# A change to a kernel

A Trainium2 kernel in raw Bass. Each change is traced through the code before it is run; then its result is given, and at the end why.

## The inputs

From the reference program:

~~~python
kernel_name = 'mk_seq_preln_d1_jaxref_r4_6cd3c4'
_drawn_inputs = setup_inputs
def setup_inputs(seed: int=0):
    np.random.seed(seed)
    _w = jnp.asarray
    def _L0_attn_setup():
        import jax, jax.numpy as jnp
        import numpy as np
        D_MODEL = 512
        N_QUERY = 4
        N_HEAD = 8
        D_HEAD = D_MODEL // (N_QUERY * N_HEAD)
        D_KV = D_HEAD * N_HEAD
        BATCH, SEQ = (2, 512)
        key = jax.random.key(seed)
        ks = jax.random.split(key, 5)
        w_scale = 1.0 / np.sqrt(D_MODEL).astype(np.float32)
        x = jax.random.normal(ks[0], (BATCH, SEQ, D_MODEL), jnp.float32)
        Wq = jax.random.normal(ks[1], (D_MODEL, D_MODEL), jnp.float32) * w_scale
        Wk = jax.random.normal(ks[2], (D_KV, D_MODEL), jnp.float32) * w_scale
        Wv = jax.random.normal(ks[3], (D_KV, D_MODEL), jnp.float32) * w_scale
        memory = jax.random.normal(ks[4], (D_KV, D_KV), jnp.float32) * 0.02
        memory_norm = jnp.ones((D_KV, 1), jnp.float32)
        memory_weight = jnp.ones((1,), jnp.float32)
        return dict(x=x, Wq=Wq, Wk=Wk, Wv=Wv, memory=memory, memory_norm=memory_norm, memory_weight=memory_weight)
    _L0_attn_in = _L0_attn_setup()
    def _L0_ffn_setup():
        import jax, jax.numpy as jnp
        import numpy as np
        _FP8_DTYPE = jnp.float8_e4m3fn
        _FP8_MAX = 448.0
        key = jax.random.key(seed)
        k_x, k_w = jax.random.split(key)
        B, S, IN, OUT = (2, 2048, 512, 512)
        x = jax.random.normal(k_x, (B, S, IN), dtype=jnp.float32)
        w_f32 = jax.random.normal(k_w, (OUT, IN), dtype=jnp.float32) * 0.02
        weight = w_f32.astype(_FP8_DTYPE)
        weight_scale = jnp.asarray(1.5, dtype=jnp.float32)
        input_scale = jnp.asarray(0.75, dtype=jnp.bfloat16)
        return {'x': x, 'weight': weight, 'weight_scale': weight_scale, 'input_scale': input_scale}
    _L0_ffn_in = _L0_ffn_setup()
    _d = {'L0_attn_x': _L0_attn_in['x'], 'L0_attn_Wq': _L0_attn_in['Wq'], 'L0_attn_Wk': _L0_attn_in['Wk'], 'L0_attn_Wv': _L0_attn_in['Wv'], 'L0_attn_memory': _L0_attn_in['memory'], 'L0_attn_memory_norm': _L0_attn_in['memory_norm'], 'L0_attn_memory_weight': _L0_attn_in['memory_weight'], 'L0_ffn_weight': _L0_ffn_in['weight'], 'L0_ffn_weight_scale': _L0_ffn_in['weight_scale'], 'L0_ffn_input_scale': _L0_ffn_in['input_scale']}
    _x0 = _d['L0_attn_x']
    _d['L0_attn_x'] = jax.random.normal(jax.random.fold_in(jax.random.key(seed), 1), (2, 2048, 512), dtype=_x0.dtype)
    del _x0
    return _d
def setup_inputs(seed=0):
    import zlib
    import numpy as np
    out = dict(_drawn_inputs(seed))
    spreads = {'L0_attn_memory_norm': (1.0, 0.2)}
    factors = {'L0_attn_Wk': 2.805, 'L0_attn_Wv': 2.705}
    for name, (base, spread) in spreads.items():
        noise = np.random.default_rng([zlib.crc32(name.encode()), seed]).standard_normal(out[name].shape)
        drawn = base * np.exp(spread * noise) if base else spread * noise
        out[name] = jnp.asarray(drawn.astype(out[name].dtype))
    for name, factor in factors.items():
        out[name] = (out[name] * factor).astype(out[name].dtype)
    return out
~~~

## The kernel

This version passes the check below. Parts that the changes do not touch are left out, as marked.

~~~python
from contextlib import ExitStack
import concourse.bass as bass
import numpy as np
from concourse import mybir
from concourse.alu_op_type import AluOpType as ALU
F32 = mybir.dt.float32
BF16 = mybir.dt.bfloat16
I32 = mybir.dt.int32
U8 = mybir.dt.uint8
ACT = mybir.ActivationFunctionType
AX = mybir.AxisListType
MAX_OVER_PARTITIONS = bass.bass_isa.ReduceOp.max
P = 128
BATCH, SEQ, DM = 2, 2048, 512
HEADS, QG, DH = 8, 4, 16
KV = HEADS * DH
CH = 512
CPB = SEQ // CH
NG = BATCH * CPB
TPC = CH // P
KT = DM // P
NT = NG * TPC
ST = SEQ // P
VW = 32
SPLIT = 3
Q_PART = (0, 0, 0, 1, 1, 2)
# ... lines 27 to 32 stand in the diff
FP8_MAX = 448.0
ONE_FREE, TWO_FREE, THREE_FREE = 1, 2, 3
# ... lines 35 to 42 left out
GUARD_LIMIT = 130.0 / (SCALE * GUARD_MARGIN)
# ... lines 44 to 55 stand in the diff
        def sem(name):
            return ctx.enter_context(nc.semaphore(name))
        ps = ctx.enter_context(nc.psum_tensor("ps", [P, 8, 512], F32))
        resid = sb("resid", [P, NT, DM], F32)
# ... lines 60 to 65 left out
        k_sum = sb("k_sum", [P, NG], F32)
# ... lines 67 to 72 left out
        q_st = sb("q_st", [P, 2, QG * CH], BF16)
        k_st = sb("k_st", [P, 2, SEQ], BF16)
# ... lines 75 to 80 left out
        xnT = pool[:, 0:4096].rearrange("p (a k s) -> p a k s", a=2, k=KT)
        xn = pool[:, 4096:6144].rearrange("p (t d) -> p t d", t=TPC)
        wqT = sb("wqT", [P, KT, DM], F32)
        wkT = sb("wkT", [P, KT, KV], F32)
        wvT = sb("wvT", [P, KT, KV], F32)
        mem_aug = sb("mem_aug", [P, KV + 1], F32)
# ... lines 87 to 97 stand in the diff
        w_val = sb("w_val", [P, KT, DM], BF16)
# ... lines 99 to 102 left out
        moments = sb("moments", [P, 2, TPC, 2], F32)
# ... lines 104 to 110 stand in the diff
        widest = sb("widest", [P, 1], F32)
        guard_rest = sb("guard_rest", [P, BATCH], F32)
        guard_parts = sb("guard_parts", [P, BATCH, SPLIT], F32)
        guard_bf = sb("guard_bf", [P, BATCH, SPLIT], BF16)
        ones_row = sb("ones_row", [P, CH], BF16)
        guard_rows = sb("guard_rows", [P, SPLIT, CH], BF16)
        wide = sb("wide", [P, 1], I32)
        row_max = sb("row_max", [P, QG * TPC], F32)
        gm_space = w_val[:, :, :].rearrange("p k o -> p (k o)")[0:QG * TPC, :]
# ... lines 120 to 133 stand in the diff
        last_ffn_tp = [ps[:, i, 0:CH // 2].bitcast(BF16) for i in range(2)]
        last_ffn = [ps[:, 2 + t, :] for t in range(TPC)]
# ... lines 136 to 154 left out
        xn_ready = sem("xn_ready")
# ... lines 156 to 170 stand in the diff
        v_tile_ready = sem("v_tile_ready")
        v_stored = [sem(f"v_stored{i}") for i in range(2)]
        am_ready = sem("am_ready")
        am_used = sem("am_used")
        n2_used = sem("n2_used")
        rnorm_ready = sem("rnorm_ready")
# ... lines 177 to 186 left out
        gm_loaded = sem("gm_loaded")
# ... lines 188 to 193 left out
        operands_loaded = [sem(f"operands_loaded{i}") for i in range(2)]
# ... lines 195 to 197 left out
        acc_read = sem("acc_read")
# ... lines 199 to 213 left out
        def _(sp):
            def load_x(c, par):
# ... lines 216 to 222 stand in the diff
            sp.sem_inc(gm_stored, 16)
# ... lines 224 to 226 left out
            def store_parts(c, it, last):
                for par in range(2):
                    if not last:
# ... lines 230 to 247 stand in the diff
                    if last and par == 0:
                        store_guard(0)
            def store_guard(b):
                sp.wait_ge(guard_rows_ready, (b + 1) * SPLIT)
# ... lines 252 to 256 left out
            def prefetch(o):
                if o < 2:
                    load_qk(o, 0, o, o, operands_loaded[o])
                elif o == 2:
                    sp.wait_ge(guard_stored, 16 * CPB * SPLIT)
                    for h in range(2):
                        load_guard(h, h, operands_loaded[h])
                elif o == 3:
                    for h in range(2):
                        load_v(0, h, h)
# ... lines 267 to 279 stand in the diff
            def v_src(b4, h):
                return v_aug[bass.ds(b4, CPB), h, :, :].rearrange("c p w -> p c w")
            def load_guard(n, par, done):
                sp.dma_start(q_st[ROWS:AUG, par, :], guard[bass.ds(n, 1), :, :].rearrange("a i s -> (a i) s"))\
                    .then_inc(done, 16)
            with sp.Fori(0, NG // 2 - 1) as it:
                store_parts(2 * it, it, False)
# ... lines 287 to 293 stand in the diff
            sp.wait_ge(wide_ready, 1)
# ... lines 295 to 301 stand in the diff
                        sp.wait_ge(gm_stored, 16 * n + 16)
                        load_qk(n, g, h, 0, gm_loaded)
                        sp.wait_ge(gm_split, n + 1)
                        sp.dma_start(guard[bass.ds(n, 1), :, :].rearrange("a i (u p) -> u (a i) p", p=P),
                                     gm_parts[:, :, :]).then_inc(gm_stored, 16)
                sp.wait_ge(gm_stored, 16 * (NG * HEADS + 1))
# ... lines 308 to 314 stand in the diff
                sp.wait_ge(pv_done, (n - 1) * ST)
# ... lines 316 to 321 stand in the diff
                sp.wait_ge(y_ready, (g + 1) * TPC + ONE_FREE)
                sp.dma_start(out_tiles[:, bass.ds(g * TPC, TPC), :], y_out[:, :, :]).then_inc(y_stored, 16)
            for h in range(HEADS):
# ... lines 325 to 331 left out
            for t in range(TPC):
                sp.wait_ge(y_ready, (NG - 1) * TPC + t + 1 + ONE_FREE)
                sp.dma_start(out_tiles[:, NT - TPC + t, :], y_out[:, t, :]).then_inc(y_stored, 16)
            sp.wait_ge(y_stored, 16 * (NG + TPC))
        @block.gpsimd
        def _(pool_e):
# ... lines 338 to 371 left out
            def chunk(c, par, last, first_guard=False):
                for o in range(QG + 1):
                    if o == 2 and not last:
                        pool_e.wait_ge(sq_ready, c * (QG + 1) + o)
                        rstd_of(c + 1, 1 - par)
                        pool_e.wait_ge(rstd_ready, c + 2)
                    i = c * (QG + 1) + o
                    slot = (par * (QG + 1) + o) % 2
                    if o == 3 and first_guard:
                        pool_e.wait_ge(sq_ready, i)
                        bound_roots(0)
                        pool_e.wait_ge(bound_root, 1)
                    pool_e.wait_ge(part1_ready, i + 1)
                    pool_e.wait_ge(n2_ready, i)
                    pool_e.tensor_tensor(sq[:, slot, :], parts[:, o, 0, :], parts[:, o, 0, :], ALU.mult)\
                        .then_inc(sq_ready, 1)
# ... lines 388 to 401 left out
            with pool_e.Fori(0, NG) as g:
                pool_e.wait_ge(f_moments, g + 1)
                pool_e.tensor_tensor(var_eps[:, :], moments[:, 0, :, 1], eps[:, :], ALU.add).then_inc(f_eps, 1)
# ... lines 405 to 408 left out
        def _(act):
            act.dma_start(resid[:, 0:TPC, :], x_tiles[:, 0:TPC, :]).then_inc(x_loaded[0], 16)
# ... lines 411 to 415 left out
            act.dma_start(s_raw[:, :], input_scale.partition_broadcast(P)).then_inc(small_loaded, 16)
# ... lines 417 to 424 stand in the diff
            act.activation(e_neg, mem_w, ACT.Exp, scale=-1.0).then_inc(e_neg_ready, 1)
            for j in range(KT + 2):
                act.wait_ge(w_turned, j + 1)
                if j < KT:
                    dst = wqT[:, j, :]
                else:
                    dst = (wkT, wvT)[j - KT][:, :, :].rearrange("p k o -> p (k o)")
                src = ps[:, j, :]
                act.activation(dst, src, ACT.Copy).then_inc(w_copied, 1)
            def copy_xnT(c, par, ks, first=False):
                if not first:
                    act.wait_ge(v_proj_ready, c)
# ... lines 437 to 465 stand in the diff
                act.activation(v_tiles[:, par, :, :, 0:DH], vp.rearrange("p (t h d) -> p h t d", t=TPC, h=HEADS),
                               ACT.Copy, scale=w_dot).then_inc(v_tile_ready, 1)
# ... lines 468 to 478 stand in the diff
                    j, q = divmod(strips[0], QG)
                    act.wait_ge(scores_ready, pair * (2 * UNITS) + v + 1)
                    act.activation(probs[:, j % PTILES, q * CH:(q + len(strips)) * CH],
                                   sc[v % SLOTS][:, 0:len(strips), :].rearrange("p a b -> p (a b)"), ACT.Exp,
                                   scale=SCALE).then_inc(probs_ready, 1)
# ... lines 484 to 488 left out
        def _(pe):
            pe.sem_inc(v_proj_ready, ONE_FREE)
            pe.wait_ge(consts_set, 6)
            pe.wait_ge(wq_loaded, 16)
            for j in range(KT + 2):
                if j == KT:
                    pe.wait_ge(wkv_loaded, 32)
                for a in range(KT):
                    src = wq_raw[:, a, j * P:j * P + P] if j < KT else wkv_raw[:, j - KT, a * P:a * P + P]
# ... lines 498 to 506 left out
            def norms(c, par, o):
                i = c * (QG + 1) + o
                pe.wait_ge(sq_ready, i + 1)
# ... lines 510 to 545 stand in the diff
                if first_guard:
                    pe.wait_ge(bound_in, 2)
                for t in range(TPC):
                    for k in range(KT):
                        last = pe.matmul(vp[:, t * P:t * P + P], xnT[:, par, k, t * P:t * P + P], wvT[:, k, :],
                                         start=(k == 0), stop=(k == KT - 1))
                last.then_inc(v_proj_ready, 1)
                norms(c, par, QG)
                if not last_chunk:
                    turn_xn(c + 1, range(KT // 2, KT))
            pe.wait_ge(w_copied, 2)
# ... lines 557 to 577 stand in the diff
                            last = pe.matmul(ps[:, c4, :], q_st[0:ROWS, 0, u * P:u * P + P],
                                             k_st[0:ROWS, 0, c4 * CH:c4 * CH + CH], start=True, stop=True)
# ... lines 580 to 586 stand in the diff
                    j, q = divmod(strip, QG)
                    for c in range(P // VW):
                        keys = j * P + c * VW
                        last = pe.matmul(sc[u % SLOTS][VW * c:VW * c + VW, x, :], k_st[0:AUG, par, keys:keys + VW],
# ... lines 591 to 600 left out
            def ffn_turn(tile):
                pe.wait_ge(xq_ready, tile + 1)
                pe.wait_ge(y_ready, tile + ONE_FREE)
# ... lines 604 to 609 left out
            def ffn_product(tile, k):
                if k == 0:
                    pe.wait_ge(xqT_ready, tile + 1)
                for c in range(P // VW):
                    last = pe.matmul(ffn_ps[VW * c:VW * c + VW, :], xqT[:, k, VW * c:VW * c + VW], wT_ffn[:, k, :],
# ... lines 615 to 627 stand in the diff
                    pe.wait_ge(dec, 8)
                    pe.wait_ge(acc_read, 1 + TWO_FREE)
# ... lines 630 to 632 left out
                last.then_inc(wf_turned, 1)
# ... lines 634 to 647 stand in the diff
                                    pe.wait_ge(y_ready, ffn + ONE_FREE)
# ... lines 649 to 657 stand in the diff
                            if u == FFN_TURN_AT:
                                pe.wait_ge(acc_read, n + TWO_FREE)
# ... lines 660 to 684 left out
            for t in range(0, TPC, 2):
                last_ffn_turn(t)
                last_ffn_turn(t + 1)
                last_ffn_product(t)
# ... lines 689 to 696 stand in the diff
            dve.sem_inc(gm_scores_used, ONE_FREE)
            dve.sem_inc(y_ready, ONE_FREE)
# ... lines 699 to 719 left out
            dve.tensor_scalar(one_plus, e_neg, 1.0, None, ALU.add).then_inc(scal, 1)
            dve.wait_ge(scal, 1)
            dve.reciprocal(w_mem, one_plus).then_inc(scal, 1)
            dve.wait_ge(scal, 2)
            dve.tensor_scalar(w_dot, w_mem, -1.0, 1.0, ALU.mult, ALU.add).then_inc(scal, 1)
            dve.tensor_scalar(mem_aug[:, 0:KV], mem_aug[:, 0:KV], w_mem, None, ALU.mult).then_inc(scal, 1)
            dve.tensor_copy(s_col, s_raw[:, :]).then_inc(scal, 1)
# ... lines 727 to 753 stand in the diff
                chunks, step = slice(b * CPB, (b + 1) * CPB), b * GUARD_STEPS
                dve.tensor_reduce(k_total[:, b:b + 1], k_sum[:, chunks], AX.X, ALU.add).then_inc(gd, 1)
                dve.tensor_reduce(bound[:, 0, b:b + 1], norm2[:, chunks, 0:QG], AX.XY, ALU.max).then_inc(gd, 1)
                dve.tensor_reduce(bound[:, 1, b:b + 1], norm2[:, chunks, QG], AX.X, ALU.max).then_inc(gd, 1)
                dve.wait_ge(gd, step + 1)
                dve.scalar_tensor_tensor(k_mean_sq[:, b:b + 1], k_total[:, b:b + 1], 1.0 / SEQ ** 2, k_total[:, b:b + 1],
                                         ALU.mult, ALU.mult).then_inc(k_mean_ready, 1)
                dve.wait_ge(gd, step + 3)
                dve.tensor_tensor(bound[:, 2, b:b + 1], bound[:, 0, b:b + 1], bound[:, 1, b:b + 1], ALU.mult).then_inc(bound_in, 1)
            def guard_products(b):
                dve.wait_ge(k_mean_norm, b + 1)
                dve.tensor_tensor(bound[:, 3, b:b + 1], bound[:, 0, b:b + 1], k_norm[b], ALU.mult).then_inc(bound_in, 1)
            def guard_value(b):
# ... lines 767 to 776 left out
                dve.tensor_tensor(guard_rest[:, b:b + 1], bound[:, 8, b:b + 1], guard_bf[:, b, 0:1], ALU.subtract).then_inc(gd, 1)
# ... lines 778 to 780 left out
                dve.tensor_tensor(guard_bf[:, b, 2:3], guard_rest[:, b:b + 1], guard_bf[:, b, 1:2], ALU.subtract).then_inc(gd, 1)
                dve.wait_ge(gd, step + 6)
                dve.tensor_copy(guard_parts[:, b, :], guard_bf[:, b, :]).then_inc(gd, 1)
            def fill_guard_rows(b):
# ... lines 785 to 787 left out
                else:
                    dve.wait_ge(guard_stored, 16 * CPB * SPLIT)
# ... lines 790 to 815 stand in the diff
                        elif o == 1:
                            guard_products(0)
                        elif o == 3:
                            guard_value(0)
# ... lines 820 to 839 stand in the diff
            dve.wait_ge(bound_all, 1)
            dve.tensor_reduce(widest[:, :], range_all[:, :], AX.X, ALU.max).then_inc(gd, 1)
# ... lines 842 to 846 left out
            with dve.If(bound_too_wide):
                with dve.Fori(0, NG * HEADS) as n:
                    for u in range(QG * TPC):
                        dve.wait_ge(gm_scores, n * (QG * TPC) + u + 1)
                        dve.tensor_reduce(row_max[:, u:u + 1], ps[:, 0:CPB, :], AX.XY, ALU.max).then_inc(gm_scores_used, 1)
                    dve.wait_ge(gm_turned, n + 1)
                    turned = ps[0:QG * TPC, 6, 0:P]
                    dve.tensor_scalar(gm_parts[:, 0, :], turned, -1.0, None, ALU.mult).then_inc(gm_step, 1)
# ... lines 855 to 859 left out
                    dve.wait_ge(gm_step, n * 3 + 3)
# ... lines 861 to 875 stand in the diff
            dve.wait_ge(dec, 1)
            dve.tensor_scalar(sign, mag, 128.0, 128.0, ALU.is_ge, ALU.mult).then_inc(dec, 1)
            dve.wait_ge(dec, 2)
            dve.tensor_tensor(mag, mag, sign, ALU.subtract).then_inc(dec, 1)
            dve.wait_ge(dec, 3)
            dve.tensor_scalar(mag.bitcast(I32), mag, 960.0, 2.0 ** 20, ALU.add, ALU.mult).then_inc(dec, 1)
            dve.wait_ge(dec, 4)
            dve.tensor_scalar(twice, mag, 2.0, -2.0 ** -6, ALU.mult, ALU.add).then_inc(dec, 1)
            dve.wait_ge(dec, 5)
            dve.tensor_tensor(mag, mag, twice, ALU.min).then_inc(dec, 1)
            dve.tensor_scalar(sign, sign, -2.0 / 128.0, 1.0, ALU.mult, ALU.add).then_inc(dec, 1)
            dve.wait_ge(dec, 7)
            dve.tensor_tensor(w_val[:, :, :], mag, sign, ALU.mult).then_inc(dec, 1)
# ... lines 889 to 944 left out
            def round_last_chunk(t0):
                g = NG - 1
                for stage in range(6):
                    for t in (t0, t0 + 1):
                        done = 5 * t0 + 2 * stage + t - t0
# ... lines 950 to 959 left out
                        elif stage == 3:
                            op = dve.tensor_scalar(big, big, 2.0 ** -6, 1.5 * 2.0 ** 20, ALU.max, ALU.mult)
                        elif stage == 4:
                            op = dve.tensor_tensor(x_s, x_s, big, ALU.add)
# ... lines 964 to 978 stand in the diff
                    add_head(g * HEADS + 2 * hp + 1, 1, g, 2 * hp + 1)
# ... lines 980 to 988 left out
def kernel(L0_attn_x, L0_attn_Wq, L0_attn_Wk, L0_attn_Wv, L0_attn_memory, L0_attn_memory_norm, L0_attn_memory_weight,
# ... lines 990 to 1008 left out
    q_aug = nc.dram_tensor("q_aug", (NG * HEADS, ROWS, QG * CH), BF16, kind="Internal").ap()
    k_aug = nc.dram_tensor("k_aug", (NG * HEADS, ROWS, CH), BF16, kind="Internal").ap()
# ... lines 1011 to 1015 left out
~~~

## The check

Each version is built for the chip and then run in the instruction-level simulator with its race detector on. The run must end, and the outputs must be finite and agree with the reference within bounds. A version can fail by a data race, a semaphore race, a deadlock, NaN or inf, wrong values, a read of memory that it has not written, or a refusal by the build. The simulator fills memory that was never written with NaN and refuses most reads of bytes that still belong to an earlier tile.

## Change 1, to the kernel above

~~~diff
--- before.py
+++ after.py
@@ -27,6 +27,8 @@
 K_PART = (0, 1, 2, 0, 1, 0)
 TERMS = len(Q_PART)
 ROWS = TERMS * DH
+QK_LOADS = TERMS + SPLIT
+HEAD_LOADS = QK_LOADS + 2
 AUG = ROWS + SPLIT
 SCALE = DH ** -0.5
 LN_EPS = 1e-5
@@ -44,12 +46,13 @@
 GUARD_OFFSET = 3.0 / SCALE
 FFN_TURN_AT = 9
 FFN_PRODUCT_AT = tuple(range(15, 15 + 4 * KT, 4))
-MEMORY_AT = 2
+MEMORY_AT = (11, 27)
 W_TURN_AT = 2 * ST - 4 * KT
 def attention_ffn(nc, x, Wq, Wk, Wv, memory, memory_norm, memory_weight, weight, weight_scale, input_scale, out,
                   q_aug, k_aug, v_aug, guard):
     x_tiles = x.rearrange("(t p) d -> p t d", p=P)
     out_tiles = out.rearrange("(t p) d -> p t d", p=P)
+    sigma_kept = nc.dram_tensor("sigma_kept", (NG * QG, P, CH), F32, kind="Internal").ap()
     with ExitStack() as ctx:
         def sb(name, shape, dt):
             return ctx.enter_context(nc.sbuf_tensor(name, shape, dt))
@@ -87,11 +90,12 @@
         parts = sb("parts", [P, QG + 1, SPLIT, CH], BF16)
         sq = sb("sq", [P, 2, CH], BF16)
         v_tiles = sb("v_tiles", [P, 2, HEADS, TPC, VW], F32)
-        work = sb("work", [P, 10, CH], F32)
-        p32, r32, neg, epos, relu = (work[:, 2 * i:2 * i + 2, :] for i in range(5))
+        work = sb("work", [P, 8, CH], F32)
+        neg, epos = work[:, 0:2, :], work[:, 2:4, :]
         y_out = sb("y_out", [P, TPC, DM], F32)
         wq_raw = y_out
         sigma = y_out
+        sigma_st = wqT[:, 0, :]
         wkv_raw = sb("wkv_raw", [P, 2, DM], F32)
         xq = wkv_raw[:, :, :].bitcast(BF16).rearrange("p a (b d) -> p (a b) d", b=2)
         w8 = sb("w8", [P, KT, DM], mybir.dt.float8e4)
@@ -104,7 +108,7 @@
         var_eps = sb("var_eps", [P, TPC], F32)
         rstd = sb("rstd", [P, 2, TPC], F32)
         rstd_s = sb("rstd_s", [P, TPC], F32)
-        rnorm = sb("rnorm", [P, 2, 2], F32)
+        rnorm = sb("rnorm", [P, 2], F32)
         norm2 = sb("norm2", [P, NG, QG + 1], F32)
         bound = sb("bound", [P, 9, BATCH], F32)
         range_all = sb("range_all", [P, BATCH], F32)
@@ -120,14 +124,13 @@
         gm_rest = gm_space[:, 0:2 * P].bitcast(F32)
         gm_parts = gm_space[:, 2 * P:2 * P + SPLIT * P].rearrange("p (i s) -> p i s", i=SPLIT)
         tp = [ps[:, i, :] for i in (0, 1)]
-        pj = [ps[:, i, :] for i in (2, 3)]
+        pj = [ps[:, i, :] for i in (2, 3, 5, 6)]
         vp = ps[:, 4, :]
-        am = ps[:, 5:7, 0:2 * (KV + 1)].rearrange("p a (b c) -> p a b c", b=2)
         n2 = ps[:, 7, :]
         k_norm = (vp[:, 0:1], n2[:, 0:1])
-        last_am = ps[:, 7, 0:2 * (KV + 1)].rearrange("p (b c) -> p b c", b=2)
         sc = [ps[:, UNIT * i:UNIT * i + UNIT, :] for i in range(SLOTS)]
         acc = [ps[:, i, :] for i in (6, 7)]
+        am = acc[1][:, 0:2 * (KV + 1)].rearrange("p (b c) -> p b c", b=2)
         ffn_ps = acc[0]
         ffn_turned = acc[0].rearrange("p (k s) -> p k s", k=KT)
         ffn_tp = acc[0][:, 0:CH // 2].bitcast(BF16)
@@ -156,15 +159,16 @@
         tp_ready = sem("tp_ready")
         xnT_ready = sem("xnT_ready")
         proj_ready = sem("proj_ready")
-        p32_ready = sem("p32_ready")
         part1_ready = sem("part1_ready")
         rest_ready = sem("rest_ready")
         part2_ready = sem("part2_ready")
         part3_ready = sem("part3_ready")
         parts_stored = [sem(f"parts_stored{i}") for i in range(QG + 1)]
-        pj_read = sem("pj_read")
+        neg_ready = sem("neg_ready")
         epos_ready = sem("epos_ready")
         sigma_ready = sem("sigma_ready")
+        sigma_stored = [sem(f"sigma_stored{i}") for i in range(QG)]
+        sigma_loaded = sem("sigma_loaded")
         sq_ready = sem("sq_ready")
         n2_ready = sem("n2_ready")
         v_proj_ready = sem("v_proj_ready")
@@ -216,7 +220,9 @@
                 sp.dma_start(resid[:, bass.ds(c * TPC, TPC), :], x_tiles[:, bass.ds(c * TPC, TPC), :])\
                     .then_inc(x_loaded[par], 16)
             for o in range(QG + 1):
-                sp.sem_inc(parts_stored[o], 16 * TERMS)
+                sp.sem_inc(parts_stored[o], 16 * SPLIT)
+            for q in range(QG):
+                sp.sem_inc(sigma_stored[q], 16)
             for par in range(2):
                 sp.sem_inc(v_stored[par], 16)
             sp.sem_inc(y_stored, 16)
@@ -230,18 +236,20 @@
                         sp.wait_ge(x_loaded[par], 16 * it + 16)
                         load_x(c + par + 2, par)
                     for o in range(QG + 1):
+                        if o < QG:
+                            sp.wait_ge(sigma_ready, (c + par) * QG + o + 1)
+                            sp.dma_start(sigma_kept[bass.ds((c + par) * QG + o, 1), :, :].rearrange("a p s -> (a p) s"),
+                                         sigma[:, o, :]).then_inc(sigma_stored[o], 16)
                         sp.wait_ge(part3_ready, (c + par) * (QG + 1) + o + 1)
                         if last and par == 1:
                             prefetch(o)
-                        for r in range(TERMS):
-                            rows = slice(r * DH, r * DH + DH)
+                        for i in range(SPLIT):
+                            rows = slice(i * DH, i * DH + DH)
                             if o < QG:
                                 dst = q_aug[bass.ds((c + par) * HEADS, HEADS), rows, o * CH:o * CH + CH]
-                                src = parts[:, o, Q_PART[r], :]
                             else:
                                 dst = k_aug[bass.ds((c + par) * HEADS, HEADS), rows, :]
-                                src = parts[:, o, K_PART[r], :]
-                            sp.dma_start(dst, src).then_inc(parts_stored[o], 16)
+                            sp.dma_start(dst, parts[:, o, i, :]).then_inc(parts_stored[o], 16)
                     sp.wait_ge(v_tile_ready, c + par + 1 + ONE_FREE)
                     sp.dma_start(v_dst(c + par), v_tiles[:, par, :, :, :].rearrange("p h t w -> p h (t w)"))\
                         .then_inc(v_stored[par], 16)
@@ -267,13 +275,21 @@
             def v_dst(c):
                 return v_aug[bass.ds(c, 1), :, :, :].rearrange("a h p w -> p (a h) w")
             def load_qk(n, g, h, par, done):
-                sp.dma_start(q_st[0:ROWS, par, :], q_aug[bass.ds(n, 1), :, :].rearrange("a r s -> (a r) s"))\
-                    .then_inc(done, 16)
+                for r in range(TERMS):
+                    sp.dma_start(q_st[r * DH:r * DH + DH, par, :],
+                                 q_aug[bass.ds(n, 1), Q_PART[r] * DH:Q_PART[r] * DH + DH, :].rearrange("a r s -> (a r) s"))\
+                        .then_inc(done, 16)
                 b4 = (g // CPB) * CPB
-                sp.dma_start(k_st[0:ROWS, par, :].rearrange("r (c s) -> r c s", c=CPB), k_src(b4, h)).then_inc(done, 16)
-            def k_src(b4, h):
-                return k_aug[bass.ds(b4 * HEADS, CPB * HEADS), :, :]\
+                first = 0
+                for rows in (SPLIT * DH, 2 * DH, DH):
+                    sp.dma_start(k_st[first:first + rows, par, :].rearrange("r (c s) -> r c s", c=CPB), k_src(b4, h, rows))\
+                        .then_inc(done, 16)
+                    first += rows
+            def k_src(b4, h, rows):
+                return k_aug[bass.ds(b4 * HEADS, CPB * HEADS), 0:rows, :]\
                     .rearrange("(c h) r s -> h r c s", c=CPB)[h, :, :, :]
+            def load_sigma(i):
+                sp.dma_start(sigma_st, sigma_kept[bass.ds(i, 1), :, :].rearrange("a p s -> (a p) s")).then_inc(sigma_loaded, 16)
             def load_v(g, h, par):
                 sp.dma_start(v_st[:, par, :, :].rearrange("p (c t) w -> p c (t w)", c=CPB), v_src((g // CPB) * CPB, h))\
                     .then_inc(operands_loaded[par], 16)
@@ -287,7 +303,10 @@
             store_parts(NG - 2, NG // 2 - 1, True)
             store_guard(1)
             for o in range(QG + 1):
-                sp.wait_ge(parts_stored[o], 16 * TERMS * (NG + 1))
+                sp.wait_ge(parts_stored[o], 16 * SPLIT * (NG + 1))
+            for q in range(QG):
+                sp.wait_ge(sigma_stored[q], 16 * (NG + 1))
+            load_sigma(0)
             for par in range(2):
                 sp.wait_ge(v_stored[par], 16 * (NG // 2 + 1))
             sp.wait_ge(guard_stored, 16 * NG * SPLIT)
@@ -295,7 +314,7 @@
             bound_too_wide = sp.value_load(wide[0:1, 0:1], min_val=0, max_val=1)
             with sp.If(bound_too_wide):
                 for par in range(2):
-                    sp.wait_ge(operands_loaded[par], 64)
+                    sp.wait_ge(operands_loaded[par], 16 * HEAD_LOADS)
                 with sp.Fori(0, NG) as g:
                     for h in range(HEADS):
                         n = g * HEADS + h
@@ -308,7 +327,7 @@
                 load_qk(0, 0, 0, 0, gm_loaded)
                 for h in range(2):
                     load_guard(h, h, gm_loaded)
-                sp.wait_ge(gm_loaded, 32 * (NG * HEADS + 2))
+                sp.wait_ge(gm_loaded, 16 * QK_LOADS * (NG * HEADS + 1) + 32)
             def load_block(g, h):
                 n = g * HEADS + h
                 par = h % 2
@@ -316,6 +335,8 @@
                 load_qk(n, g, h, par, operands_loaded[par])
                 load_v(g, h, par)
                 load_guard(n, par, operands_loaded[par])
+                if par == 0:
+                    load_sigma(g * QG + h // 2)
             for h in range(2, HEADS):
                 load_block(0, h)
             def store_chunk(g):
@@ -417,8 +438,6 @@
             act.dma_start(mem_aug[:, 0:KV], memory).then_inc(small_loaded, 16)
             act.dma_start(mem_aug[:, KV:KV + 1], memory_norm).then_inc(small_loaded, 16)
             act.sem_inc(xnT_ready, TWO_FREE)
-            act.sem_inc(p32_ready, TWO_FREE)
-            act.sem_inc(pj_read, ONE_FREE)
             act.sem_inc(v_tile_ready, ONE_FREE)
             act.sem_inc(probs_ready, THREE_FREE)
             act.wait_ge(small_loaded, 80)
@@ -437,29 +456,33 @@
                 for k in ks:
                     act.wait_ge(tp_ready, c * KT + k + 1)
                     act.activation(xnT[:, par, k, :], tp[k % 2], ACT.Copy).then_inc(xnT_ready, 1)
-            def exp_neg(c, par, o):
-                act.wait_ge(pj_read, c * QG + o + 1 + ONE_FREE)
+            def first_part(c, o):
+                i = c * (QG + 1) + o
+                act.wait_ge(proj_ready, i + 1)
+                act.wait_ge(parts_stored[o], 16 * SPLIT * (c + 1))
+                act.activation(parts[:, o, 0, :], pj[i % len(pj)], ACT.Copy).then_inc(part1_ready, 1)
+            def exp_neg(c, o):
+                i = c * QG + o
+                act.activation(neg[:, o % 2, :], pj[(c * (QG + 1) + o) % len(pj)], ACT.Relu, scale=-1.0).then_inc(neg_ready, 1)
+                if i >= 2:
+                    act.wait_ge(sigma_ready, i - 1)
+                act.wait_ge(neg_ready, i + 1)
                 act.activation(epos[:, o % 2, :], neg[:, o % 2, :], ACT.Exp, scale=-1.0).then_inc(epos_ready, 1)
-            def second_part(c, par, o):
-                act.wait_ge(rest_ready, c * (QG + 1) + o + 1 + TWO_FREE)
-                act.activation(parts[:, o, 1, :], r32[:, (par * (QG + 1) + o) % 2, :], ACT.Copy).then_inc(part2_ready, 1)
-            def chunk(c, par, last):
+            def second_part(c, o):
+                i = c * (QG + 1) + o
+                act.wait_ge(rest_ready, i + 1)
+                act.activation(parts[:, o, 1, :], pj[i % len(pj)], ACT.Copy).then_inc(part2_ready, 1)
+            def chunk(c, par):
+                last = c == NG - 1
                 for o in range(QG + 1):
-                    i = c * (QG + 1) + o
-                    slot = (par * (QG + 1) + o) % 2
-                    act.wait_ge(proj_ready, i + 1)
-                    act.wait_ge(rest_ready, i + 1)
-                    act.activation(p32[:, slot, :], pj[slot], ACT.Copy).then_inc(p32_ready, 1)
+                    first_part(c, o)
                     if o < QG:
-                        act.wait_ge(sigma_ready, c * QG + o + 1)
-                        act.activation(relu[:, o % 2, :], pj[slot], ACT.Relu)
-                        act.activation(neg[:, o % 2, :], pj[slot], ACT.Relu, scale=-1.0).then_inc(pj_read, 1)
-                    if o < QG:
-                        exp_neg(c, par, o)
-                        second_part(c, par, o)
+                        exp_neg(c, o)
+                    if o > 0:
+                        second_part(c, o - 1)
                 if not last:
                     copy_xnT(c + 1, 1 - par, range(KT // 2))
-                second_part(c, par, QG)
+                second_part(c, QG)
                 act.wait_ge(v_proj_ready, c + 1 + ONE_FREE)
                 act.wait_ge(v_stored[par], (c - par) * 8 + 16)
                 act.wait_ge(scal, 4)
@@ -468,11 +491,8 @@
                 if not last:
                     copy_xnT(c + 1, 1 - par, range(KT // 2, KT))
             copy_xnT(0, 0, range(KT), first=True)
-            with act.Fori(0, NG // 2 - 1) as it:
-                chunk(2 * it, 0, False)
-                chunk(2 * it + 1, 1, False)
-            chunk(NG - 2, 0, False)
-            chunk(NG - 1, 1, True)
+            for c in range(NG):
+                chunk(c, c % 2)
             with act.Fori(0, NG * HEADS // 2) as pair:
                 for v in range(2 * UNITS):
                     strips = UNIT_STRIPS[v % UNITS]
@@ -510,36 +530,26 @@
                 pe.wait_ge(n2_used, i + 1)
                 pe.matmul(n2, head_ones[:, :], sq[:, (par * (QG + 1) + o) % 2, :], start=True, stop=True)\
                     .then_inc(n2_ready, 1)
-            def memory_products(c, q):
-                pe.wait_ge(sigma_ready, c * QG + q + 1 + TWO_FREE)
-                pe.wait_ge(am_used, c * QG + q + ONE_FREE)
-                for t in range(TPC):
-                    last = pe.matmul(am[:, t // 2, t % 2, :], sigma[:, q, t * P:t * P + P], mem_aug[:, :],
-                                     start=True, stop=True)
-                last.then_inc(am_ready, 1)
             def mean_key_norm(b):
                 pe.wait_ge(k_mean_ready, b + 1)
                 pe.matmul(k_norm[b], head_ones[:, :], k_mean_sq[:, b:b + 1], start=True, stop=True).then_inc(k_mean_norm, 1)
-            def chunk(c, par, first_chunk=False, first_guard=False, last_chunk=False):
+            def chunk(c, par, first_guard=False):
+                last_chunk = c == NG - 1
                 for o in range(QG + 1):
-                    if o == 1:
-                        pe.wait_ge(p32_ready, c * (QG + 1) + TWO_FREE)
-                    else:
-                        pe.wait_ge(pj_read, c * QG + max(o - 1, 0) + ONE_FREE)
+                    i = c * (QG + 1) + o
+                    if i >= len(pj):
+                        pe.wait_ge(part3_ready, i - len(pj) + 1)
                     for k in range(KT):
                         if o == 0:
                             pe.wait_ge(xnT_ready, c * KT + k + 1 + TWO_FREE)
                         w = wqT[:, k, o * P:o * P + P] if o < QG else wkT[:, k, :]
-                        last = pe.matmul(pj[(par * (QG + 1) + o) % 2], w, xnT[:, par, k, :],
-                                         start=(k == 0), stop=(k == KT - 1))
+                        last = pe.matmul(pj[i % len(pj)], w, xnT[:, par, k, :], start=(k == 0), stop=(k == KT - 1))
                     last.then_inc(proj_ready, 1)
                     if o >= 1:
                         norms(c, par, o - 1)
                     if first_guard and o == 1:
                         pe.wait_ge(v_tile_ready, c + 1)
                         mean_key_norm(0)
-                    if not first_chunk and o < QG:
-                        memory_products(c - 1, o)
                 if not last_chunk:
                     turn_xn(c + 1, range(KT // 2))
                 pe.wait_ge(v_tile_ready, c + 1)
@@ -557,21 +567,15 @@
             turn_xn(0, range(KT))
             pe.wait_ge(w_copied, KT + 2)
             pe.wait_ge(scal, 4)
-            chunk(0, 0, first_chunk=True)
-            chunk(1, 1)
-            with pe.Fori(1, NG // 2 - 1) as it:
-                chunk(2 * it, 0)
-                chunk(2 * it + 1, 1)
-            chunk(NG - 2, 0, first_guard=True)
-            chunk(NG - 1, 1, last_chunk=True)
+            for c in range(NG):
+                chunk(c, c % 2, first_guard=c == NG - 2)
             mean_key_norm(1)
-            pe.wait_ge(am_used, (NG - 1) * QG + ONE_FREE)
             pe.wait_ge(v_tile_ready, NG + ONE_FREE)
             pe.wait_ge(wide_ready, 1)
             bound_too_wide = pe.value_load(wide[0:1, 0:1], min_val=0, max_val=1)
             with pe.If(bound_too_wide):
                 with pe.Fori(0, NG * HEADS) as n:
-                    pe.wait_ge(gm_loaded, n * 32 + 32)
+                    pe.wait_ge(gm_loaded, n * (16 * QK_LOADS) + 16 * QK_LOADS)
                     for u in range(QG * TPC):
                         pe.wait_ge(gm_scores_used, n * (QG * TPC) + u + ONE_FREE)
                         for c4 in range(CPB):
@@ -580,7 +584,7 @@
                         last.then_inc(gm_scores, 1)
                     pe.wait_ge(gm_scores_used, n * (QG * TPC) + QG * TPC + ONE_FREE)
                     pe.transpose(ps[0:QG * TPC, 6, 0:P], row_max[:, :], ident[:, :]).then_inc(gm_turned, 1)
-                pe.wait_ge(gm_loaded, 32 * (NG * HEADS + 2))
+                pe.wait_ge(gm_loaded, 16 * QK_LOADS * (NG * HEADS + 1) + 32)
             def scores(n, par, u):
                 pe.wait_ge(probs_ready, n * UNITS + u - SLOTS + 1 + THREE_FREE)
                 for x, strip in enumerate(UNIT_STRIPS[u]):
@@ -615,13 +619,17 @@
                                      start=(k == 0), stop=(k == KT - 1))
                 if k == KT - 1:
                     last.then_inc(ffn_ready, 1)
-            def last_memory_products(i):
-                q, half_q = divmod(i, 2)
-                pe.wait_ge(sigma_ready, NG * QG + TWO_FREE)
-                pe.wait_ge(am_used, (NG - 1) * QG + i + ONE_FREE)
+            def memory_products(i, half_q):
+                if half_q == 0:
+                    pe.wait_ge(sigma_loaded, i * 16 + 16)
+                    pe.wait_ge(acc_read, i * 2 + TWO_FREE)
+                else:
+                    pe.wait_ge(am_used, i * 2 + 1 + ONE_FREE)
                 for t in range(2):
-                    tokens = (2 * half_q + t) * P
-                    last = pe.matmul(last_am[:, t, :], sigma[:, q, tokens:tokens + P], mem_aug[:, :], start=True, stop=True)
+                    for c in range(P // VW):
+                        tokens = (2 * half_q + t) * P + c * VW
+                        last = pe.matmul(am[VW * c:VW * c + VW, t, :], sigma_st[:, tokens:tokens + VW], mem_aug[:, :],
+                                         start=True, stop=True)
                 last.then_inc(am_ready, 1)
             def turn_ffn_weight(k):
                 if k == 0:
@@ -634,14 +642,14 @@
             def pair(n0, trip, first=False, weight_read=False, ffn=None):
                 for par in range(2):
                     n = n0 + par
-                    pe.wait_ge(operands_loaded[par], trip * 64 + 64)
+                    pe.wait_ge(operands_loaded[par], trip * (16 * HEAD_LOADS) + 16 * HEAD_LOADS)
                     for u in range(UNITS):
                         scores(n, par, u)
                         if u >= SLOTS:
                             if u == SLOTS:
                                 pe.wait_ge(acc_read, n + 1)
-                                if first and par == 1:
-                                    pe.wait_ge(am_used, (NG + 1) * QG + ONE_FREE)
+                                if par == 1:
+                                    pe.wait_ge(am_used, trip * 2 + 2 + ONE_FREE)
                                 if weight_read and par == 0:
                                     pe.wait_ge(wf_copied, KT)
                                 if ffn is not None and par == 0:
@@ -649,9 +657,8 @@
                             weigh_v(n, par, u - SLOTS)
                         elif not (first and par == 0):
                             weigh_v(n - 1, 1 - par, UNITS + u - SLOTS)
-                        if first and par == 0:
-                            if u % 2 == 0 and 0 <= u - MEMORY_AT < 4 * QG:
-                                last_memory_products((u - MEMORY_AT) // 2)
+                        if par == 0 and u in MEMORY_AT:
+                            memory_products(trip, MEMORY_AT.index(u))
                         if first and par == 1 and u in range(W_TURN_AT, W_TURN_AT + 4 * KT, 4):
                             turn_ffn_weight((u - W_TURN_AT) // 4)
                         if ffn is not None and par == 1:
@@ -689,8 +696,6 @@
                 last_ffn_product(t + 1)
         @block.vector
         def _(dve):
-            dve.sem_inc(rest_ready, TWO_FREE)
-            dve.sem_inc(sigma_ready, TWO_FREE)
             dve.sem_inc(am_used, ONE_FREE)
             dve.sem_inc(acc_read, TWO_FREE)
             dve.sem_inc(n2_used, ONE_FREE)
@@ -727,27 +732,13 @@
             dve.wait_ge(scal, 5)
             dve.reciprocal(inv_s, s_col).then_inc(scal, 1)
             dve.tensor_tensor(sw, s_col, ws_col, ALU.mult).then_inc(scal, 1)
-            def finish(c, par, o):
+            def last_part(c, o):
                 i = c * (QG + 1) + o
-                slot = (par * (QG + 1) + o) % 2
                 dve.wait_ge(part2_ready, i + 1)
-                dve.tensor_tensor(parts[:, o, 2, :], r32[:, slot, :], parts[:, o, 1, :], ALU.subtract)\
-                    .then_inc(part3_ready, 1)
-                if o < QG:
-                    dve.wait_ge(epos_ready, c * QG + o + 1)
-                    dve.scalar_tensor_tensor(sigma[:, o, :], epos[:, o % 2, :], -1.0, relu[:, o % 2, :],
-                                             ALU.add, ALU.add).then_inc(sigma_ready, 1)
-                dve.wait_ge(n2_ready, i + 1)
-                dve.tensor_reduce(norm2[:, bass.ds(c, 1), o], n2, AX.X, ALU.max).then_inc(n2_used, 1)
-            def memory_part(c, q):
-                dve.wait_ge(am_ready, c * QG + q + 1)
-                dve.reciprocal(rnorm[:, :, :], am[:, :, :, KV]).then_inc(rnorm_ready, 1)
-                dve.wait_ge(rnorm_ready, c * QG + q + 1)
-                for t in range(TPC):
-                    row = resid[:, bass.ds(c * TPC + t, 1), q * KV:q * KV + KV].rearrange("p a d -> p (a d)")
-                    last = dve.scalar_tensor_tensor(row, am[:, t // 2, t % 2, 0:KV], rnorm[:, t // 2, t % 2:t % 2 + 1], row,
-                                                    ALU.mult, ALU.add)
-                last.then_inc(am_used, 1)
+                dve.tensor_tensor(parts[:, o, 2, :], pj[i % len(pj)], parts[:, o, 1, :], ALU.subtract).then_inc(part3_ready, 1)
+            def largest_norm(c, o):
+                dve.wait_ge(n2_ready, c * (QG + 1) + o + 1)
+                dve.tensor_reduce(norm2[:, c:c + 1, o], n2, AX.X, ALU.max).then_inc(n2_used, 1)
             GUARD_STEPS = 10
             def guard_sums(b):
                 dve.wait_ge(n2_used, (b + 1) * CPB * (QG + 1) + ONE_FREE)
@@ -790,26 +781,27 @@
                 for i in range(SPLIT):
                     dve.tensor_scalar(guard_rows[:, i, :], ones_row[:, :], guard_parts[:, b, i:i + 1], None, ALU.mult)\
                         .then_inc(guard_rows_ready, 1)
-            def chunk(c, par, first_chunk=False, first_guard=False, last_chunk=False):
+            def chunk(c, par, first_guard=False):
+                last_chunk = c == NG - 1
                 for o in range(QG + 1):
                     i = c * (QG + 1) + o
-                    slot = (par * (QG + 1) + o) % 2
+                    here = pj[i % len(pj)]
+                    if o < QG:
+                        dve.wait_ge(epos_ready, c * QG + o + 1)
+                        dve.wait_ge(sigma_stored[o], 16 * (c + 1))
+                        dve.scalar_tensor_tensor(sigma[:, o, :], epos[:, o % 2, :], -1.0, here, ALU.add, ALU.max)\
+                            .then_inc(sigma_ready, 1)
+                    else:
+                        dve.wait_ge(proj_ready, i + 1)
+                        dve.tensor_reduce(k_sum[:, c:c + 1], here, AX.X, ALU.add)
+                    dve.wait_ge(part1_ready, i + 1)
+                    dve.tensor_tensor(here, here, parts[:, o, 0, :], ALU.subtract).then_inc(rest_ready, 1)
+                    if o >= 1:
+                        last_part(c, o - 1)
+                        largest_norm(c, o - 1)
                     if o == 1 and not last_chunk:
                         dve.wait_ge(stats_ready, c + 2)
-                    dve.wait_ge(p32_ready, i + 1 + TWO_FREE)
-                    dve.wait_ge(parts_stored[o], (c + 1) * (16 * TERMS))
-                    dve.tensor_copy(parts[:, o, 0, :], p32[:, slot, :]).then_inc(part1_ready, 1)
-                    if o == 1 and not last_chunk:
                         mean_and_variance(1 - par)
-                    if o == QG:
-                        dve.tensor_reduce(k_sum[:, bass.ds(c, 1)], p32[:, slot, :], AX.X, ALU.add)
-                    dve.wait_ge(part1_ready, i + 1)
-                    dve.tensor_tensor(r32[:, slot, :], p32[:, slot, :], parts[:, o, 0, :], ALU.subtract)\
-                        .then_inc(rest_ready, 1)
-                    if o >= 1:
-                        finish(c, par, o - 1)
-                    if not first_chunk and o < QG:
-                        memory_part(c - 1, o)
                     if first_guard:
                         if o == 0:
                             guard_sums(0)
@@ -820,20 +812,15 @@
                             fill_guard_rows(0)
                     if o == 2 and not last_chunk:
                         normalise(c + 1, 1 - par)
-                if not (first_guard or last_chunk):
+                last_part(c, QG)
+                largest_norm(c, QG)
+                if c + 2 < NG:
                     dve.wait_ge(x_loaded[par], (c - par) * 8 + 32)
-                finish(c, par, QG)
-                if not (first_guard or last_chunk):
                     statistics(c + 2)
             dve.wait_ge(x_loaded[1], 16)
             statistics(1)
-            chunk(0, 0, first_chunk=True)
-            chunk(1, 1)
-            with dve.Fori(1, NG // 2 - 1) as it:
-                chunk(2 * it, 0)
-                chunk(2 * it + 1, 1)
-            chunk(NG - 2, 0, first_guard=True)
-            chunk(NG - 1, 1, last_chunk=True)
+            for c in range(NG):
+                chunk(c, c % 2, first_guard=c == NG - 2)
             guard_sums(1)
             guard_products(1)
             guard_value(1)
@@ -861,15 +848,7 @@
                     dve.tensor_tensor(gm_parts[:, 2, :], gm_rest[:, :], gm_parts[:, 1, :], ALU.subtract).then_inc(gm_split, 1)
                 dve.wait_ge(gm_stored, 16 * (NG * HEADS + 1))
             for q in range(QG):
-                for half_q in range(2):
-                    k = (NG - 1) * QG + 2 * q + half_q
-                    dve.wait_ge(am_ready, k + 1)
-                    dve.reciprocal(rnorm[:, 0, :], last_am[:, :, KV]).then_inc(rnorm_ready, 1)
-                    dve.wait_ge(rnorm_ready, k + 1)
-                    for t in range(2):
-                        row = resid[:, NT - TPC + 2 * half_q + t, q * KV:q * KV + KV]
-                        last = dve.scalar_tensor_tensor(row, last_am[:, t, 0:KV], rnorm[:, 0, t:t + 1], row, ALU.mult, ALU.add)
-                    last.then_inc(am_used, 1)
+                dve.wait_ge(sigma_stored[q], 16 * (NG + 1))
             dve.wait_ge(w8_loaded, 16)
             mag, sign, twice = work[:, 0:4, :], work[:, 4:8, :], y_out[:, :, :]
             dve.tensor_copy(mag, w8[:, :, :].bitcast(U8)).then_inc(dec, 1)
@@ -964,15 +943,28 @@
                         else:
                             op = dve.tensor_tensor(xq[:, t, :], x_s, big, ALU.subtract)
                         op.then_inc(xq_ready if stage == 5 else last_step, 1)
+            def add_memory(g, q):
+                for half_q in range(2):
+                    i = (g * QG + q) * 2 + half_q
+                    dve.wait_ge(am_ready, i + 1)
+                    dve.reciprocal(rnorm[:, :], am[:, :, KV]).then_inc(rnorm_ready, 1)
+                    dve.wait_ge(rnorm_ready, i + 1)
+                    for t in range(2):
+                        row = resid[:, bass.ds(g * TPC + 2 * half_q + t, 1), bass.ds(q * KV, KV)].rearrange("p a d -> p (a d)")
+                        last = dve.scalar_tensor_tensor(row, am[:, t, 0:KV], rnorm[:, t:t + 1], row, ALU.mult, ALU.add)
+                    last.then_inc(am_used, 1)
+            add_memory(0, 0)
             add_head(0, 0, 0, 0)
             copy_ffn_weight()
             add_head(1, 1, 0, 1)
             with dve.Fori(1, HEADS // 2) as hp:
+                add_memory(0, hp)
                 for par in range(2):
                     add_head(2 * hp + par, par, 0, 2 * hp + par)
             with dve.Fori(1, NG) as g:
                 round_to_float8(g - 1)
                 with dve.Fori(0, HEADS // 2) as hp:
+                    add_memory(g, hp)
                     next_ffn_tile(g - 1, hp)
                     add_head(g * HEADS + 2 * hp, 0, g, 2 * hp)
                     ffn_out(g - 1, hp)
~~~

### Trace

1. The hunks.
- Constants: `QK_LOADS = 9`, `HEAD_LOADS = 11`, `MEMORY_AT = (11, 27)`; new DRAM tensor `sigma_kept`.
- Buffers: `work` shrinks to 8 rows, `neg`, `epos` in rows 0:4; `sigma_st = wqT[:, 0, :]`; `rnorm` is [P, 2].
- PSUM: `pj` in banks 2, 3, 5, 6; `am` in `acc[1]`, bank 7.
- Semaphores: `p32_ready`, `pj_read` go; `neg_ready`, `sigma_stored[4]`, `sigma_loaded` come.
- SP: stores `sigma`, 3 stores per part, `load_qk` issues 9 DMAs, `load_sigma` added.
- ACT: `first_part`, `exp_neg`, `second_part` read `pj` directly; loop unrolled.
- PE: `pj[i % 4]` gated by `part3_ready`; `memory_products` moves into `pair`.
- DVE: in-place subtract on `pj`, `sigma` by max, `add_memory` in the attention loops; free counts on `rest_ready` and `sigma_ready` go.

2. Load counts. `load_qk` issues 6 + 3 = 9 DMAs; `load_v` and `load_guard` make 11, so `operands_loaded[par]` gains 176 per trip, matching `trip * 176 + 176`. The K rows 0:48, 0:32, 0:16 land at 0, 48, 80 and give parts (0,1,2,0,1,0), which is `K_PART`. `parts_stored[o]` starts at 48, gains 48 per chunk and ends at 48 · 9 = 432, the final wait. The fallback has 64 · 144 + 144 + 32 increments, matching `16 * QK_LOADS * 65 + 32`.

3. Rotation of `pj`. With i = 5c + o, i = 0..3 take banks 2, 3, 5, 6, and i = 4 returns to bank 2 after `part3_ready >= 1`. That increment sits on `last_part`, which waits `part2_ready`, so every ACT and DVE read of the bank is behind it. At i = 39 the wait is 36 and the bank is 6. No overwrite comes early.

4. ACT against DVE on one bank, o < QG. ACT reads `pj` in `first_part` and in the Relu of `exp_neg`. DVE waits `epos_ready`, raised by the Exp that waited `neg_ready`; ACT's queue is FIFO, so both reads are finished before DVE reads `here`. `second_part` waits `rest_ready >= i + 1`, and `last_part` waits `part2_ready`. The accesses alternate strictly for these parts.

5. The same bank at o = QG. For c = 0, i = 4, bank 2, ACT runs `act.wait_ge(proj_ready, i + 1)` and then copies `pj[0]` into `parts[:, 4, 0, :]`. DVE runs `dve.wait_ge(proj_ready, i + 1)` and then `dve.tensor_reduce(k_sum[:, c:c + 1], here, ...)`. The wait on `part1_ready` stands after the reduce, not before. Does anything else separate the two reads? ACT arrives after `second_part(0, 2)`, which needs `rest_ready >= 3`. DVE arrives after `last_part(0, 2)`, which waits on that same `second_part`, and after `largest_norm(0, 2)`. Both engines are therefore free to read bank 2, all 128 partitions, with no semaphore between them. The Trainium skill, "PSUM — Partial Sum Buffer", states that two different engines on one bank and quadrant collide, a ScalarE read against a VectorE read included. The old reduce read `p32` in SBUF. This is an unordered bank conflict, repeated for i = 9, 14, ..., 39.

6. The in-place subtract. `dve.scalar_tensor_tensor(sigma[:, o, :], ..., here, ...)` reads `here`; then comes `dve.wait_ge(part1_ready, i + 1)`, and `dve.tensor_tensor(here, here, parts[:, o, 0, :], ALU.subtract)` writes it. `part1_ready` comes from ACT and says nothing about DVE's earlier read; there is no wait on `sigma_ready`. At o = QG the reduce carries no increment at all. The Trainium skill, "VectorE: DVE Perf Modes", states that a same-engine read after write needs a semaphore; for a write after a read on the in-order DVE queue the Trainium skill does not say. It stays a possible finding from i = 0 on. Each of these instructions has one PSUM tensor input and an fp32 write, which is legal.

7. `neg` and `epos` slots. For i = 2 the Relu writes `neg[:, 0, :]`, last read by the Exp of i = 0 on ACT. Before it stands `second_part(0, 0)` with `rest_ready >= 1`; that subtract followed DVE's wait on `epos_ready >= 1`, so the Exp is complete. At o = 0 of chunk 1, slot 0 was last read at o = 2, covered by `second_part(0, 2)`. For `epos`, `sigma_ready >= i - 1` gives 1 at i = 2 and 30 at i = 31, the reader two steps back. These slots are closed by those waits.

8. `sigma` and its store. DVE waits `sigma_stored[o] >= 16 * (c + 1)`: 16 free at c = 0, 128 at c = 7. SP waits `sigma_ready` before each store, and the next store on that semaphore needs the next DVE write, so only one is in flight. `sigma` aliases `wq_raw`; PE waits `w_copied >= 6` before the first projection. The `twice` alias is covered by the new wait for 144. The value max(exp(min(x,0)) − 1, x) differs from the old exp(min(x,0)) − 1 + relu(x)? For x > 0 it is max(0, x) = x; for x < 0, eˣ − 1 ≥ x. They agree.

9. `sigma_st` over `wqT[:, 0, :]`. `load_sigma(0)` follows `part3_ready >= 40` in `store_parts`, which is behind the last projection matmul. Later loads follow `sp.wait_ge(pv_done, (n - 1) * ST)`; for n = 2 that is head 0's 16 value steps. Whether that increment comes after `memory_products(0, 1)` at u = 27 depends on `UNITS` and `weigh_v`, which are left out. The index `g * QG + h // 2` equals the trip number, and `sigma_loaded >= 16 i + 16` matches.

10. `am` in bank 7. Trip 0, half 0 waits `acc_read >= 2`, the free count. The earlier users of bank 7 are `n2` and `k_norm[1]`; PE's `wide_ready` wait follows DVE's guard steps. Trip 1 waits 4, which is head 1 read out of `acc[1]`. Half 1 waits `am_used >= 2i + 2`, and `par == 1` waits `2 * trip + 3`, both halves done. The 258 columns fit one bank. Inside `add_memory`, half 1's reciprocal rewrites `rnorm` after `am_ready`, which PE raises only after `am_used`. On DVE `add_memory(g, hp)` precedes `next_ffn_tile`, and PE's FFN work in `par == 1` comes later, so no cycle shows. `add_head` is left out.

11. Cycles in the projection phase. DVE at o runs `last_part(c, o - 1)`, needing `second_part(c, o - 1)`, which ACT issues after `exp_neg(c, o)` and which needs only `rest_ready` of o − 1. `largest_norm` needs `norms`, issued after projection o. PE's `part3_ready` wait looks four steps back. Every wait points to an earlier step.

12. Weighing. Counts, values and operands agree. The unordered ACT and DVE reads of `pj` in step 5 exist on every schedule, first at i = 4 in bank 2. The DVE write after read of step 6 is earlier but only possible, and is of the same kind. The version is expected to fail by a data race in PSUM in chunk 0.

Verdict before the run: it fails with a data race (chance of passing: 30 in 100).

### Result

The version failed with a data race.

~~~text
PsumBankConflict: PSUM bank conflict (core 0): Activation READ(ps) and the earlier DVE READ(ps) both use PSUM bank 2, partitions 0-31, and nothing orders them: the earlier instruction is DVE instruction #46 and engine Activation is only synchronized with DVE instructions through #37.
Prior Instruction I-5921 : DVE TensorReduce wait:S[proj_ready]>=5 out=[dt.float32@k_sum_set:[[8, 128], [1, 1]]] in=[dt.float32@ps_set+1024:[[4096, 128], [1, 512]]] op=AluOpType.add axis=AxisListType.X 
Current Instruction I-1702 : ACT Activation wait:S[parts_stored4]>=48 out=[dt.bfloat16@parts_set+6144:[[7680, 128], [1, 512]]] in=[dt.float32@ps_set+1024:[[4096, 128], [1, 512]], 0, 1, 0] func=ActivationFunctionType.Copy  update:S[part1_ready]++1
~~~

## Trying a fix

Step 5 found it: DVE #46, the `tensor_reduce` into `k_sum`, waits only `proj_ready>=5`, and ACT's Copy reads the same bank 2 after `parts_stored4>=48`. ACT knows DVE only through #37. The reduce must wait for the Copy's `part1_ready`; ACT's next read already waits `rest_ready`.

~~~diff
--- before.py
+++ after.py
@@ -793,5 +793,5 @@
                             .then_inc(sigma_ready, 1)
                     else:
-                        dve.wait_ge(proj_ready, i + 1)
+                        dve.wait_ge(part1_ready, i + 1)
                         dve.tensor_reduce(k_sum[:, c:c + 1], here, AX.X, ALU.add)
                     dve.wait_ge(part1_ready, i + 1)
~~~

`part1_ready >= i + 1` follows the Copy's read, and that Copy itself waited `proj_ready`, so the reduce also comes after the matmuls. ACT reads the bank again only after `rest_ready`, raised by the subtract behind the reduce. The Copy waits on nothing that DVE does later, so no cycle arises. The DVE write after read of step 6 matches the old reuse of `r32`. The main risk is a hidden fault in the attention loops, whose helpers are left out. Chance of passing: 76 in 100.

The patched version passed the check.

The run confirms that the replaced wait removes the conflict at all eight o = QG parts; the patched version was not run on a chip. It cures the fault: ACT's copy now completes before the reduce reads the bank. It gives up the overlap of those two reads, and the reduce can no longer run ahead of the Copy. The later wait on the same count is now redundant in this branch. The forecast's worry about the attention loops rested on left-out helpers, and no fault showed there. Its comparison with the old reuse of `r32` does not hold: the old subtract waited for the `part1_ready` of DVE's own `tensor_copy`, which DVE issued after its last read of that slot, while the new subtract waits for a `part1_ready` that ACT raises.

## Why change 1 failed

The rule comes from the Trainium skill, "PSUM — Partial Sum Buffer": two engines may not use one bank and quadrant at once, reads against reads included. In the kernel before the change this reduce read `p32` in SBUF. A chip would be harmed whenever the reads overlap: the same page reports status 1004 and mostly wrong data (not run).

The trace in hindsight. Step 5 decided it and holds, with the right pair, bank 2 and i = 4. The doubt of step 6, DVE writing `here` after its own read with no semaphore for that read, stands in the patched version too: the reduce still carries no increment, and the wait between it and the subtract is on ACT's `part1_ready`. The check accepts that; for the chip it settles nothing. Step 9 rested on the left-out `UNITS` and `weigh_v`, step 10 on the left-out `add_head`; the patched version leaves the lines of steps 9 and 10 as they are, so the check accepts them.

To carry over. When an SBUF staging copy is removed and ACT and DVE read a projection's PSUM bank directly, check in every loop branch that each DVE access to a bank and quadrant, read or write, is ordered against each ACT access to it. Both waiting on the matmul's semaphore does not order them.
